# A change to a kernel

A Trainium2 kernel in raw Bass. Each change is traced through the code before it is run; then its result is given, and at the end why.

## The inputs

From the reference program:

~~~python
kernel_name = 'mk_xattn_seq_d2_seqx_r4_96f1b7'
~~~

The reference program's inputs, by name, type and shape:

~~~text
x: float32 [8, 256, 256]
ctx_1024: float32 [8, 256, 256]
L0_xattn_mmha_wq: float32 [256, 256]
L0_xattn_mmha_wq_b: float32 [256]
L0_xattn_mmha_wk: float32 [256, 256]
L0_xattn_mmha_wk_b: float32 [256]
L0_xattn_mmha_wv: float32 [256, 256]
L0_xattn_mmha_wv_b: float32 [256]
L0_xattn_mmha_wo: float32 [256, 256]
L0_xattn_mmha_wo_b: float32 [256]
L0_xattn_mha_wq: float32 [256, 256]
L0_xattn_mha_wq_b: float32 [256]
L0_xattn_mha_wk: float32 [256, 256]
L0_xattn_mha_wk_b: float32 [256]
L0_xattn_mha_wv: float32 [256, 256]
L0_xattn_mha_wv_b: float32 [256]
L0_xattn_mha_wo: float32 [256, 256]
L0_xattn_mha_wo_b: float32 [256]
L0_xattn_ln1_g: float32 [256]
L0_xattn_ln1_b: float32 [256]
L0_xattn_ln2_g: float32 [256]
L0_xattn_ln2_b: float32 [256]
L0_xattn_ln3_g: float32 [256]
L0_xattn_ln3_b: float32 [256]
L0_xattn_ffn_w1: float32 [256, 1024]
L0_xattn_ffn_b1: float32 [1024]
L0_xattn_ffn_w2: float32 [1024, 256]
L0_xattn_ffn_b2: float32 [256]
L1_xattn_sa_wq: float32 [256, 256]
L1_xattn_sa_bq: float32 [256]
L1_xattn_sa_wk: float32 [256, 256]
L1_xattn_sa_bk: float32 [256]
L1_xattn_sa_wv: float32 [256, 256]
L1_xattn_sa_bv: float32 [256]
L1_xattn_sa_wo: float32 [256, 256]
L1_xattn_sa_bo: float32 [256]
L1_xattn_ca_wq: float32 [256, 256]
L1_xattn_ca_bq: float32 [256]
L1_xattn_ca_wk: float32 [256, 256]
L1_xattn_ca_bk: float32 [256]
L1_xattn_ca_wv: float32 [256, 256]
L1_xattn_ca_bv: float32 [256]
L1_xattn_ca_wo: float32 [256, 256]
L1_xattn_ca_bo: float32 [256]
L1_xattn_ln1_g: float32 [256]
L1_xattn_ln1_b: float32 [256]
L1_xattn_ln2_g: float32 [256]
L1_xattn_ln2_b: float32 [256]
L1_xattn_ln3_g: float32 [256]
L1_xattn_ln3_b: float32 [256]
L1_xattn_router_w: float32 [256, 8]
L1_xattn_router_b: float32 [8]
L1_xattn_e_w1: float32 [8, 256, 1024]
L1_xattn_e_b1: float32 [8, 1024]
L1_xattn_e_w2: float32 [8, 1024, 256]
L1_xattn_e_b2: float32 [8, 256]
~~~

## The kernel

This version passes the check below. Parts that the changes do not touch are left out, as marked.

~~~python
from contextlib import ExitStack
import numpy as np
import concourse.bass as bass
from concourse import mybir
F32 = mybir.dt.float32
F32R = mybir.dt.float32r
BF16 = mybir.dt.bfloat16
U32 = mybir.dt.uint32
I32 = mybir.dt.int32
ALU = mybir.AluOpType
ACT = mybir.ActivationFunctionType
AX_X = mybir.AxisListType.X
P = 128
B, S, D = 8, 256, 256
H, DK = 16, 16
FF, E = 1024, 8
TILES = S // P
KC = D // P
FC = FF // P
HPC = H // KC
LANES = 4
TURNS = B // LANES
CALLS = 4
NCALL = CALLS * LANES
ALL_TILES = B * TILES
# ... lines 26 to 28 left out
GROUP = 256
GT = GROUP // P
TOP = 2
REGION = 2 * B * S
EXPERT_TILES = REGION // GROUP
SLOT_TILES = (TOP * B * S + E * (GROUP - 1)) // GROUP
assert SLOT_TILES % 2 == 1
# ... lines 36 to 42 stand in the diff
       "vector": {"max": 0.5, "q": 1.7, "k": 1.7, "wo": 1.2, "down": 2, "turn": 0.5, "out": 0.6, "ln": 1.3, "apply": 3, "router": 0.5},
       "gpsimd": {"T": 1, "ln": 1.4},
       "sync": {"ctx": 2, "q": 2, "k": 2, "shift": 1, "store": 1}}
MAX_PACE = 0.75
CAUSAL = (True, False, True, False)
def plan_slot(s):
    steps = []
    if 0 <= s - 3 < NCALL:
        c, lane = divmod(s - 3, LANES)
        steps += [(0.9, "weigh", lane, (c, 3)), (1.3, "out", lane, (c, 1)), (2.5, "turn", lane, c), (3.5, "out_T", lane, c), (5, "wo", lane, c)]
        if c == 1:
            steps += [(5.5, "ln", lane, FFN), (5.5, "apply", lane, FFN), (9.2, "T", lane, FFN)]
            steps += [(10.2 + j, "up", lane, j) for j in range(FC // 2)]
            steps += [(14.4, "down", lane, FFN)]
# ... lines 57 to 64 stand in the diff
        steps += [(25, "free", lane, "late") for lane in (2, 3)]
        steps += [(0, "load", lane, "early") for lane in (0, 1)]
    if s < NCALL:
        c, lane = divmod(s, LANES)
        if c == 0:
            steps += [(1, "ctx", lane, 0)]
        if s == 0:
            steps += [(0, "ln", lane, c), (0, "apply", lane, c)]
        steps += [(1.5, "T", lane, c), (4, "q", lane, c), (6.5, "k", lane, c), (9, "v", lane, c)]
    if s + 1 < NCALL and (s + 1) // LANES != 2:
        c, lane = divmod(s + 1, LANES)
        steps += [(5.5, "ln", lane, c), (5.5, "apply", lane, c)]
    if 0 <= s - 1 < NCALL:
        c, lane = divmod(s - 1, LANES)
        steps += [(MAX_PACE * h, "max", lane, (c, h)) for h in range(H)]
        steps += [(MAX_PACE * H + 1.4, "shift", lane, c)]
    if 0 <= s - 2 < NCALL:
        c, lane = divmod(s - 2, LANES)
        steps += [(h + 0.1, "head", lane, (c, h)) for h in range(H)]
        steps += [(4 * g + 5.6, "weigh", lane, (c, g)) for g in range(3)]
        steps += [(10.7, "out", lane, (c, 0))]
    return [(s * H + at, kind, lane, arg) for at, kind, lane, arg in steps]
STEPS = sorted((step for s in range(NCALL + 3) for step in plan_slot(s)), key=lambda step: step[0])
def count_steps():
    place, total = {}, {}
    for _, kind, lane, arg in STEPS:
# ... lines 91 to 96 left out
USES = {"ctx": 1, "T": 1, "q": 1, "k": 1, "v": 1, "shift": 1, "turn": 2, "out_T": 1, "wo": 1, "up": 1, "down": 1, "final_T": 1, "router": 1, "rank": 1}
def count_work():
    uses, n = {}, 0
    for _, kind, lane, arg in STEPS:
# ... lines 101 to 104 left out
WORK, WORK_TOTAL, WORK_PER_BANK = count_work()
def build(nc, t, out):
    with ExitStack() as ctx:
        def sb(name, shape, dt=F32):
            return ctx.enter_context(nc.sbuf_tensor(name, shape, dt))
        x_rows = nc.dram_tensor("x_rows", [B, S, D], F32).ap()
        slots_x = nc.dram_tensor("slots_x", [X_TILES * GROUP, D], F32).ap()
        ident = sb("ident", [P, P])
        minus_half = sb("minus_half", [P, TILES])
        eps = sb("eps", [P, TILES])
        top = sb("top", [P, ALL_TILES, E])
# ... lines 116 to 125 stand in the diff
        def ring(n, name, shape, dt=F32):
            return [sb(f"{name}{i}", shape, dt) for i in range(n)]
        def psum(name):
            return ctx.enter_context(nc.psum_tensor(name, [P, 512], F32))
        def sem(name):
            return ctx.enter_context(nc.semaphore(name))
        wq = [sb(f"wq{c}", [P, KC, D]) for c in range(CALLS)]
        wk = [sb(f"wk{c}", [P, KC, D]) for c in range(CALLS)]
        wv = [sb(f"wv{c}", [P, KC, D]) for c in range(CALLS)]
        wo = [sb(f"wo{c}", [P, KC, D]) for c in range(CALLS)]
        w1 = sb("w1", [P, KC, FF])
        w2 = sb("w2", [P, FC, D])
# ... lines 138 to 141 left out
        bo = sb("bo", [P, CALLS, D])
        b2 = sb("b2", [P, D])
# ... lines 144 to 146 left out
        post = {3: "L1_xattn_ln1", FINAL: "L1_xattn_ln2"}
        gain = {k: sb(f"gain_{k}", [P, D]) for k in post}
        shift = {k: sb(f"shift_{k}", [P, D]) for k in post}
# ... lines 150 to 152 left out
        x = ring(LANES, "x", [P, TILES, D])
        cT = ring(LANES, "cT", [P, KC, S])
# ... lines 155 to 157 left out
        ctx_in = ring(2, "ctx_in", [P, TILES, D])
        h = ring(2, "h", [P, TILES, D])
# ... lines 160 to 165 left out
        before = sb("before", [P, P], BF16)
# ... lines 167 to 170 left out
        index_f = sb("index_f", [P, TILES, TOP])
        chosen = [sb(f"chosen{i}", [P, TILES, E]) for i in range(TOP)]
        both = sb("both", [P, TILES * E], BF16)
# ... lines 174 to 180 stand in the diff
        probs = ring(8, "probs", [P, TILES * S])
        inv_sum = sb("inv_sum", [P, TILES, H])
        o = sb("o", [P, TILES, D])
# ... lines 184 to 189 left out
        centred = sb("centred", [P, TILES, D])
# ... lines 191 to 202 left out
        x_in = [sem(f"x_in{i}") for i in range(LANES)]
# ... lines 204 to 228 left out
        x_ready = sem("x_ready")
        hidden_ready = sem("hidden_ready")
        final_T_ready = sem("final_T_ready")
# ... lines 232 to 241 stand in the diff
            return it * TOTAL[kind] + PLACE[kind, lane, arg] + 1
        def filled(it, kind, lane, arg, j=0):
            return it * WORK_TOTAL + WORK[kind, lane, arg, j][0] + 1
        def bank(kind, lane, arg, j=0):
            return work[WORK[kind, lane, arg, j][1]]
        def freed(kind, lane, arg, j=0):
            return work_free[WORK[kind, lane, arg, j][1]]
        def bank_uses(it, kind, lane, arg, j=0):
            _, b, k = WORK[kind, lane, arg, j]
# ... lines 251 to 253 left out
        def run(it, step, lag):
            own = [(at + lag.get(kind, 0), kind, lane, arg) for at, kind, lane, arg in STEPS if kind in step]
            for _, kind, lane, arg in sorted(own, key=lambda one: one[0]):
                step[kind](it, lane, arg)
# ... lines 258 to 262 left out
        SCATTER = 16 * TOP * TILES
# ... lines 264 to 270 left out
        def _(sp):
# ... lines 272 to 288 left out
            sp.dma_start(slots_x[E * REGION:E * REGION + GROUP, :].rearrange("(g p) d -> p g d", p=P), zeros[:].unsqueeze(1).to_broadcast([P, GT, D])).then_inc(zeroed, 16)
            def stack_q(it, lane, c):
                buf = (c * LANES + lane) % 3
                sp.wait_ge(q_hi_ready, nth(it, "q", lane, c))
                for half in range(KC):
                    for row in (0, 2 * DK):
                        at = half * 64 + row
                        sp.dma_start(q_stack[buf][at:at + DK].bitcast(F32), q_hi[:, half, :].bitcast(F32)).then_inc(stacked[buf], 16)
                rows = q_stack[buf][3 * DK:3 * DK + 65:64].bitcast(F32)
                sp.dma_start(rows, zeros[0:2].unsqueeze(1).to_broadcast([2, HPC, S])).then_inc(stacked[buf], 16)
                sp.wait_ge(q_lo_ready, nth(it, "q", lane, c))
                for half in range(KC):
                    at = half * 64 + DK
                    sp.dma_start(q_stack[buf][at:at + DK].bitcast(F32), q_lo[:, half, :].bitcast(F32)).then_inc(stacked[buf], 16)
            def stack_k(it, lane, c):
                buf = (c * LANES + lane) % 3
                sp.wait_ge(k_hi_ready, nth(it, "k", lane, c))
                for half in range(KC):
                    for row in (0, DK):
                        at = half * 64 + row
                        sp.dma_start(k_stack[buf][at:at + DK].bitcast(F32), k_hi[:, half, :].bitcast(F32)).then_inc(stacked[buf], 16)
                sp.wait_ge(k_lo_ready, nth(it, "k", lane, c))
                for half in range(KC):
                    at = half * 64 + 2 * DK
                    sp.dma_start(k_stack[buf][at:at + DK].bitcast(F32), k_lo[:, half, :].bitcast(F32)).then_inc(stacked[buf], 16)
            def stack_shift(it, lane, c):
                sp.wait_ge(shift_T_ready, nth(it, "shift", lane, c))
# ... lines 316 to 318 left out
            def next_context(it, lane, _):
                sp.wait_ge(ctx_T_ready, nth(it, "ctx", lane, 0))
# ... lines 321 to 324 left out
            def store(it, lane, _):
                sp.wait_ge(work_full, filled(it, "final_T", lane, FINAL))
                sp.dma_start(rows_of(x_rows, it, lane), x[lane][:]).then_inc(stored, 16)
            def load(it, lane, when):
                if when == "late":
                    sp.wait_ge(x_free[lane - 2], it + FREE_AT_FIRST)
                    load_x(it, lane)
                else:
                    sp.wait_ge(scattered[lane], SCATTER * (it + 1))
# ... lines 334 to 337 left out
            for lane in (0, 1):
                sp.wait_ge(x_in[lane], 16 * (TURNS + 1))
            for lane in range(LANES):
                sp.wait_ge(scattered[lane], SCATTER * TURNS)
            for i in range(2):
                sp.wait_ge(ctx_loaded[i], 16 * (2 * TURNS + 1))
        @block.gpsimd
        def _(pool):
# ... lines 346 to 354 left out
            pool.iota(next_slot[:], pattern=[[REGION, E]], base=0, channel_multiplier=0, allow_small_or_imprecise_dtypes=True)
# ... lines 356 to 360 left out
            for m in (ident, ident_b):
# ... lines 362 to 366 left out
            pool.sem_inc(consts, 1)
            def inverse_root(it, lane, stage):
                pool.wait_ge(var_ready, nth(it, "ln", lane, stage))
                pool.tensor_tensor(var_eps[:], mean_var[:, :, 1], eps[:], ALU.add)
                pool.drain()
                pool.tensor_tensor(rstd[:], var_eps[:], minus_half[:], ALU.pow).then_inc(rstd_ready, 1)
            pool.wait_ge(loaded_rows, 16 * FIRST_ROWS)
            def add_bias(it, lane, stage):
                if stage == 1 and lane == 0:
                    pool.wait_ge(loaded_rest, 16 * REST_ROWS)
                pool.wait_ge(work_full, filled(it, "T", lane, stage))
# ... lines 378 to 385 stand in the diff
                    for j in range(TOP):
                        pool.indirect_dma_start(slots_x, bass.IndirectOffsetOnAxis(ap=slots[lane][:, j, i:i + 1], axis=0), x[lane][:, i, :], None).then_inc(scattered[lane], 16)
            def free_x(it, lane, _):
                pool.wait_ge(scattered[lane], SCATTER * (it + 1))
                pool.sem_inc(x_free[lane - 2], 1)
            with pool.Fori(0, TURNS) as it:
                run(it, {"ln": inverse_root, "T": add_bias, "scatter": scatter, "free": free_x}, LAG["gpsimd"])
        @block.tensor
        def _(pe):
# ... lines 395 to 401 stand in the diff
                return bank(kind, lane, arg, j)
            def transpose_rows(dst, src):
                for k in range(KC):
                    for i in range(TILES):
                        last = pe.transpose(dst[:, k * S + i * P:k * S + (i + 1) * P], src[:, i, k * P:(k + 1) * P], ident[:])
                return last
            def ctx_T(it, lane, _):
                pe.wait_ge(ctx_loaded[lane % 2], 16 * (it * 2 + lane // 2 + 1))
                transpose_rows(take(it, "ctx", lane, 0), ctx_in[lane % 2]).then_inc(work_full, 1)
# ... lines 411 to 428 left out
            def project_k(it, lane, c):
                if not CAUSAL[c]:
                    pe.wait_ge(ctx_T_ready, nth(it, "ctx", lane, 0))
# ... lines 432 to 455 left out
            def shift_T(it, lane, c):
# ... lines 457 to 478 left out
            def weigh_values(it, lane, arg):
                c, g = arg
                n = c * LANES + lane
                dst, at = pv[g // 2], (g % 2) * S
# ... lines 483 to 494 left out
            def turn(it, lane, c):
                n = c * LANES + lane
                for i in range(2):
                    pe.wait_ge(u_ready[i], call(it, n) + 1 + FREE_AT_FIRST)
                for qt in range(TILES):
                    dst = take(it, "turn", lane, c, qt)
                    for g in range(H // 4):
                        last = pe.transpose(dst[:, g * P:(g + 1) * P], u[n % 2][:, g, qt * P:(qt + 1) * P], ident[:])
                    last.then_inc(work_full, 1)
            def out_T(it, lane, c):
                pe.wait_ge(o_ready, nth(it, "turn", lane, c))
                transpose_rows(take(it, "out_T", lane, c), o).then_inc(work_full, 1)
            def out_project(it, lane, c):
                pe.wait_ge(oT_ready, nth(it, "out_T", lane, c))
                project_rows(it, "wo", lane, c, wo[c], oT, KC)
            def final_T(it, lane, stage):
                pe.wait_ge(h_ready, nth(it, "ln", lane, stage))
                transpose_rows(take(it, "final_T", lane, stage), x[lane]).then_inc(work_full, 1)
            def router(it, lane, stage):
                pe.wait_ge(final_T_ready, nth(it, "final_T", lane, stage))
# ... lines 515 to 524 left out
            def up(it, lane, j):
# ... lines 526 to 534 left out
            def down(it, lane, _):
                pe.wait_ge(hidden_ready, nth(it, "up", lane, FC // 2 - 1))
# ... lines 537 to 542 left out
        def _(act):
# ... lines 544 to 561 left out
            for k, name in post.items():
                act.dma_start(gain[k][:], t[name + "_g"].partition_broadcast(P)).then_inc(loaded_rest, 16)
                act.dma_start(shift[k][:], t[name + "_b"].partition_broadcast(P)).then_inc(loaded_rest, 16)
# ... lines 565 to 570 left out
            def ctx_T(it, lane, _):
                act.wait_ge(work_full, filled(it, "ctx", lane, 0))
                act.activation(cT[lane][:].rearrange("p k s -> p (k s)"), bank("ctx", lane, 0)[:], ACT.Copy).then_inc(freed("ctx", lane, 0), 1)
                act.drain()
                act.sem_inc(ctx_T_ready, 1)
            def rows_T(it, lane, stage):
# ... lines 577 to 587 left out
                act.sem_inc(hT_ready, 1)
            def final_T(it, lane, stage):
                act.wait_ge(work_full, filled(it, "final_T", lane, stage))
# ... lines 591 to 604 stand in the diff
                    for half in range(KC):
                        last = act.activation(dst[:, half, :], bank(kind, lane, c)[:, half * S:(half + 1) * S], ACT.Identity, bias=bias[:, c, half:half + 1])
                    last.then_inc(ready, 1)
                return step
            def shift_T(it, lane, c):
                act.wait_ge(work_full, filled(it, "shift", lane, c))
                act.activation(neg_max_T[:], bank("shift", lane, c)[0:H, 0:S], ACT.Copy).then_inc(shift_T_ready, 1)
                act.drain()
                act.sem_inc(freed("shift", lane, c), 1)
            def values(it, lane, c):
                act.wait_ge(work_full, filled(it, "v", lane, c))
                act.activation(v[(c * LANES + lane) % 3][:, :, :, 0:DK], bank("v", lane, c)[:].rearrange("p (t h d) -> p t h d", t=TILES, d=DK), ACT.Copy).then_inc(freed("v", lane, c), 1)
                act.drain()
                act.sem_inc(v_ready, 1)
            def out_T(it, lane, c):
                act.wait_ge(work_full, filled(it, "out_T", lane, c))
                for k in range(KC):
                    last = act.activation(oT[:, k, :], bank("out_T", lane, c)[:, k * S:(k + 1) * S], ACT.Identity, bias=bv[:, c, k:k + 1])
                last.then_inc(oT_ready, 1)
                act.drain()
                act.sem_inc(freed("out_T", lane, c), 1)
            def up(it, lane, j):
                act.wait_ge(work_full, filled(it, "up", lane, j))
                for m in range(2):
                    f = 2 * j + m
                    act.activation(hidden[:, f, :], bank("up", lane, j)[:, m * S:(m + 1) * S], ACT.Relu, bias=b1[:, f:f + 1])
                act.drain()
                act.sem_inc(freed("up", lane, j), 1)
                act.sem_inc(hidden_ready, 1)
            def exps(it, lane, arg):
                c, hd = arg
                n = c * LANES + lane
                width = S + P if CAUSAL[c] else TILES * S
                act.wait_ge(s2_full, call(it, n) * H + hd + 1)
                if hd % 4 == 0:
                    act.wait_ge(weighed[hd // 4 % 2], call(it, n) * 2 + hd // 8 + FREE_AT_FIRST)
# ... lines 641 to 647 stand in the diff
                dve.memset(k_stack[i][:].bitcast(F32), 1.0)
                dve.memset(q_stack[i][:].bitcast(F32), 0.0)
            dve.drain()
# ... lines 651 to 661 left out
            def norm(it, lane, stage):
# ... lines 663 to 671 left out
                dve.sem_inc(var_ready, 1)
# ... lines 673 to 686 left out
            def lo_part(kind, hi, dst, bias, hi_ready, ready):
                def step(it, lane, c):
                    if c == 1 and lane == 0:
                        dve.wait_ge(loaded_rest, 16 * REST_ROWS)
                    dve.wait_ge(hi_ready, nth(it, kind, lane, c))
                    for half in range(KC):
                        dve.scalar_tensor_tensor(out=dst[:, half, :], in0=bank(kind, lane, c)[:, half * S:(half + 1) * S], scalar=bias[:, c, half:half + 1],
                                                 in1=hi[:, half, :].bitcast(F32), op0=ALU.add, op1=ALU.subtract)
                    dve.drain()
                    dve.sem_inc(ready, 1)
                    dve.sem_inc(freed(kind, lane, c), 1)
# ... lines 698 to 714 left out
            def normalise(it, lane, c):
                for qt in range(TILES):
                    dve.wait_ge(work_full, filled(it, "turn", lane, c, qt))
# ... lines 718 to 720 left out
                    dve.tensor_tensor(o[:, qt, :].rearrange("p (h d) -> p h d", d=DK), src[:, :, 0:DK],
                                      inv_sum[:, qt, :].unsqueeze(2).to_broadcast([P, H, DK]), ALU.mult).then_inc(freed("turn", lane, c, qt), 1)
                dve.drain()
                dve.sem_inc(o_ready, 1)
            def residual(it, kind, lane, arg, stage):
# ... lines 726 to 729 left out
                dve.sem_inc(freed(kind, lane, arg), 1)
            def choose(it, lane, stage):
                dve.wait_ge(work_full, filled(it, "router", lane, stage))
                src = bank("router", lane, stage)[:, 0:TILES * E].rearrange("p (t e) -> p t e", e=E)
                dve.tensor_tensor(logits[:], src, router_b[:].unsqueeze(1).to_broadcast([P, TILES, E]), ALU.add).then_inc(freed("router", lane, stage), 1)
# ... lines 735 to 740 left out
                dve.tensor_copy(top[:, bass.ds((it * LANES + lane) * TILES, TILES), :], ordered[:])
# ... lines 742 to 745 left out
                for i in range(TOP):
                    dve.tensor_tensor(chosen[i][:], iota_e[:].unsqueeze(1).to_broadcast(wide), index_f[:, :, i:i + 1].to_broadcast(wide), ALU.is_equal)
                dve.drain()
                dve.tensor_tensor(both[:].rearrange("p (t e) -> p t e", e=E), chosen[0][:], chosen[1][:], ALU.add).then_inc(both_ready, 1)
            def give_slots(it, lane, stage):
                dve.wait_ge(work_full, filled(it, "rank", lane, stage))
                src = bank("rank", lane, stage)[:, 0:2 * TILES * E].rearrange("p (w t e) -> p w t e", w=2, e=E)
                for i in range(TILES):
                    dve.tensor_tensor(slot_e[:, i, :], src[:, 0, i, :], next_slot[:], ALU.add)
                    dve.drain()
                    dve.tensor_tensor(next_slot[:], src[:, 1, i, :], next_slot[:], ALU.add)
                    dve.drain()
                dve.sem_inc(freed("rank", lane, stage), 1)
                for i in range(TOP):
                    dve.tensor_tensor(slot_chosen[i][:], chosen[i][:], slot_e[:], ALU.mult)
                dve.drain()
                for i in range(TOP):
# ... lines 763 to 770 stand in the diff
                              "max": row_max, "out": copy_out, "turn": normalise,
                              "wo": lambda it, lane, c: residual(it, "wo", lane, c, c),
                              "down": lambda it, lane, _: residual(it, "down", lane, FFN, FFN),
                          "router": choose, "rank": give_slots}, LAG["vector"])
def count_residuals():
    place, n = {}, 0
    for _, kind, lane, arg in STEPS:
        if kind in ("wo", "down"):
            place[kind, lane, arg] = n
# ... lines 780 to 786 stand in the diff
        def two(name, shape, dt=F32):
            return [sb(f"{name}{i}", shape, dt) for i in range(2)]
        def sem(name):
            return ctx.enter_context(nc.semaphore(name))
        x_all = sb("x_all", [P, ALL_TILES, D])
        b1 = sb("e_b1", [P, E, FC])
        gain = sb("ln3_gain", [P, D])
        shift = sb("ln3_shift", [P, D])
# ... lines 795 to 800 stand in the diff
        past = sb("past", [P, PLACES, E])
        tiles_past = sb("tiles_past", [P, PLACES, E])
        passed = sb("passed", [P, PLACES])
        start = sb("start", [P, PLACES])
        source_f = sb("source_f", [P, PLACES])
        tile_expert = sb("tile_expert", [P, PLACES], I32)
        tile_source = sb("tile_source", [P, PLACES], I32)
# ... lines 808 to 819 left out
        w2 = sb("e_w2", [P, FC, D])
        w1_hi, w1_lo = two("e_w1_hi", [P, KC, FF], F32R), two("e_w1_lo", [P, KC, FF], F32R)
        w2_hi, w2_lo = two("e_w2_hi", [P, FC, D], F32R), two("e_w2_lo", [P, FC, D], F32R)
        b1_e = two("e_b1_", [P, FC])
        b2_e = two("e_b2_", [P, D])
        rows = two("rows", [P, GT, D])
        rows_hi, rows_lo = two("rows_hi", [P, KC, GROUP], F32R), two("rows_lo", [P, KC, GROUP], F32R)
        hidden = sb("e_hidden", [P, FC, GROUP])
        hidden_hi, hidden_lo = two("e_hidden_hi", [P, FC, GROUP], F32R), two("e_hidden_lo", [P, FC, GROUP], F32R)
        result = two("result", [P, GT, D])
        GOT = 4
        got = [sb(f"got{i}", [P, TOP, TILES, D]) for i in range(GOT)]
# ... lines 832 to 835 left out
        centred = sb("centred_e", [P, TILES, D])
        y = two("e_y", [P, TILES, D])
        bank = [ctx.enter_context(nc.psum_tensor(f"moe{i}", [P, 512], F32)) for i in range(8)]
        up_bank, down_bank, turn_bank = bank[0:4], bank[4:6], bank[6:8]
        slots_y = nc.dram_tensor("slots_y", [SLOT_TILES * GROUP, D], F32).ap()
        x_tiles = slots_x.rearrange("(s g p) d -> p (s g) d", p=P, g=GT)
        y_tiles = slots_y.rearrange("(s g p) d -> p (s g) d", p=P, g=GT)
        gate = sem("gate")
# ... lines 844 to 849 stand in the diff
        w1_loaded, w2_loaded = sem("w1_loaded"), sem("w2_loaded")
        b2_loaded = [sem(f"b2_loaded{i}") for i in range(2)]
        rows_loaded = [sem(f"rows_loaded{i}") for i in range(2)]
# ... lines 853 to 855 left out
        w2_lo_ready = sem("w2_lo_ready")
# ... lines 857 to 859 left out
        up_full = sem("up_full")
# ... lines 861 to 864 left out
        down_full = sem("down_full")
# ... lines 866 to 873 left out
        QUARTERS = FC // 2
# ... lines 875 to 877 left out
        def _(sp):
# ... lines 879 to 882 left out
            def expert(s):
                return sp.value_load(tile_expert[0:1, bass.ds(s, 1)], min_val=0, max_val=E - 1)
            def source(s):
                return sp.value_load(tile_source[0:1, bass.ds(s, 1)], min_val=0, max_val=E * EXPERT_TILES)
            def fetch_first(e):
                sp.dma_start(w1[:], w1_rows[:, bass.ds(e * KC, KC), :]).then_inc(w1_loaded, 16)
            def fetch_second(e):
                sp.dma_start(w2[:], w2_rows[:, bass.ds(e * FC, FC), :]).then_inc(w2_loaded, 16)
            def fetch_bias(e, i):
                sp.dma_start(b2_e[i][:].unsqueeze(1), t["L1_xattn_e_b2"][bass.ds(e, 1), :].partition_broadcast(P)).then_inc(b2_loaded[i], 16)
            def fetch_rows(at, i):
                sp.dma_start(rows[i][:], x_tiles[:, bass.ds(at * GT, GT), :]).then_inc(rows_loaded[i], 16)
            def write(s, i):
                sp.wait_ge(result_ready, s + 1)
                sp.dma_start(y_tiles[:, bass.ds(s * GT, GT), :], result[i][:]).then_inc(written[i], 16)
            sp.wait_ge(tiles_known, 1)
            e0, e1 = expert(0), expert(1)
            fetch_first(e0)
# ... lines 901 to 907 stand in the diff
            fetch_first(e1)
            sp.wait_ge(w2_lo_ready, QUARTERS)
            fetch_second(e1)
            fetch_bias(e1, 1)
            sp.dma_start(x_all[:], x_rows.rearrange("b (t p) d -> p (b t) d", p=P)).then_inc(x_loaded, 16)
            sp.dma_start(gain[:], t["L1_xattn_ln3_g"].partition_broadcast(P)).then_inc(small, 16)
            sp.dma_start(shift[:], t["L1_xattn_ln3_b"].partition_broadcast(P)).then_inc(small, 16)
            def step(n, i, e, at):
                sp.wait_ge(rows_T_full, n + 1)
                fetch_rows(at, i)
                sp.wait_ge(w1_lo_ready, (n + 2) * QUARTERS)
# ... lines 919 to 938 stand in the diff
                sp.wait_ge(rows_loaded[i], 16 * (PAIRS + 2 - i))
            out_rows = out.rearrange("b (t p) d -> p (b t) d", p=P)
# ... lines 941 to 946 left out
        def _(pool):
# ... lines 948 to 950 left out
            pool.sem_inc(made, 1)
            def second_high(s, i):
                pool.wait_ge(w2_loaded, 16 * (s + 1))
                pool.sem_inc(gate, 1)
# ... lines 955 to 966 stand in the diff
            def inverse_root(b):
                pool.wait_ge(var_ready, b + 1)
                pool.tensor_tensor(rstd[:], var_eps[:], minus_half[:], ALU.pow).then_inc(rstd_ready, 1)
            for b in range(B):
                if b >= GOT:
                    pool.wait_ge(summed, b - GOT + 1)
                for m in range(TILES):
                    for j in range(TOP):
                        at = j * ALL_TILES + b * TILES + m
                        pool.indirect_dma_start(got[b % GOT][:, j, m, :], None, slots_y, bass.IndirectOffsetOnAxis(ap=result_slot[:, at:at + 1], axis=0)).then_inc(gathered[b], 16)
# ... lines 977 to 980 left out
        def _(pe):
            def turn(n, i, nth):
                pe.wait_ge(rows_loaded[i], 16 * nth)
                for k in range(KC):
                    for m in range(GT):
                        last = pe.transpose(turn_bank[i][:, k * GROUP + m * P:k * GROUP + (m + 1) * P], rows[i][:, m, k * P:(k + 1) * P], ident[:])
                last.then_inc(rows_T_full, 1)
# ... lines 988 to 991 left out
            def up(n, i):
                pe.wait_ge(rows_lo_ready, n + 1)
                for q in range(QUARTERS):
                    pe.wait_ge(w1_lo_ready, n * QUARTERS + q + 1)
                    if not isinstance(n, int):
                        pe.wait_ge(hidden_ready, (n - 1) * QUARTERS + q + 1)
                    for m in range(2):
                        f = 2 * q + m
                        for k in range(KC):
                            last = pair_products(up_bank[q][:, m * GROUP:(m + 1) * GROUP], [w[i][:, k, f * P:(f + 1) * P] for w in (w1_hi, w1_lo)],
                                                 [r[i][:, k, :] for r in (rows_hi, rows_lo)], k == 0, k == KC - 1)
                    last.then_inc(up_full, 1)
            def down(n, i):
                for m in range(GT):
                    for f in range(FC):
                        if m == 0 and f % 2 == 0:
                            pe.wait_ge(w2_lo_ready, n * QUARTERS + f // 2 + 1)
                            pe.wait_ge(hidden_lo_ready, n * QUARTERS + f // 2 + 1)
                        last = pair_products(down_bank[i][:, m * D:(m + 1) * D], [h[i][:, f, m * P:(m + 1) * P] for h in (hidden_hi, hidden_lo)],
                                             [w[i][:, f, :] for w in (w2_hi, w2_lo)], f == 0, f == FC - 1)
# ... lines 1012 to 1022 stand in the diff
        def _(act):
            def first_high(s, i, q):
                if q == 0:
# ... lines 1026 to 1034 stand in the diff
                    if not isinstance(n, int):
                        act.wait_ge(hidden_lo_ready, (n - 1) * QUARTERS + q + 1)
                    act.wait_ge(up_full, n * QUARTERS + q + 1)
                    for m in range(2):
                        f = 2 * q + m
                        last = act.activation(hidden[:, f, :], up_bank[q][:, m * GROUP:(m + 1) * GROUP], ACT.Gelu, bias=b1_e[i][:, f:f + 1])
# ... lines 1041 to 1052 stand in the diff
                    step(j * 2 + 2 - i, i)
        @block.vector
        def _(dve):
# ... lines 1056 to 1061 stand in the diff
            then(dve.tensor_scalar(tiles_i[:], counts[:], float(GROUP - 1), None, ALU.add))
            then(dve.tensor_scalar(tiles_i[:], tiles_i[:], GROUP.bit_length() - 1, None, ALU.logical_shift_right))
            dve.tensor_copy(tiles_f[:], tiles_i[:])
            then(dve.tensor_copy(ends[0][:], tiles_i[:]))
            at = 0
            for step in (1, 2, 4):
                dve.tensor_copy(ends[1 - at][:, 0:step], ends[at][:, 0:step])
                then(dve.tensor_tensor(ends[1 - at][:, step:], ends[at][:, step:], ends[at][:, :-step], ALU.add))
                at = 1 - at
            end = ends[at]
            then(dve.tensor_tensor(past[:], end[:].unsqueeze(1).to_broadcast([P, PLACES, E]), iota_s[:].unsqueeze(2).to_broadcast([P, PLACES, E]), ALU.is_le))
            dve.tensor_tensor(tiles_past[:], past[:], tiles_f[:].unsqueeze(1).to_broadcast([P, PLACES, E]), ALU.mult)
            then(dve.tensor_reduce(passed[:], past[:], AX_X, ALU.add))
            dve.tensor_reduce(start[:], tiles_past[:], AX_X, ALU.add)
            dve.tensor_scalar(tile_expert[:], passed[:], float(E - 1), None, ALU.min)
            then(dve.scalar_tensor_tensor(out=source_f[:], in0=passed[:], scalar=float(EXPERT_TILES), in1=iota_s[:], op0=ALU.mult, op1=ALU.add))
            then(dve.tensor_tensor(source_f[:], source_f[:], start[:], ALU.subtract))
            then(dve.tensor_scalar(tile_source[:], source_f[:], float(E * EXPERT_TILES), None, ALU.min))
            dve.sem_inc(tiles_known, 1)
            def fetch_bias(s, i):
                e = dve.value_load(tile_expert[0:1, bass.ds(s, 1)], min_val=0, max_val=E - 1)
                dve.tensor_copy(b1_e[i][:].unsqueeze(1), b1[:, bass.ds(e, 1), :]).then_inc(b1_ready, 1)
            def first_low(s, i, q):
                dve.wait_ge(w1_hi_ready, s * QUARTERS + q + 1)
                cols = slice(q * 2 * P, (q + 1) * 2 * P)
                dve.tensor_tensor(w1_lo[i][:, :, cols], w1[:, :, cols], w1_hi[i][:, :, cols].bitcast(F32), ALU.subtract).then_inc(w1_lo_ready, 1)
            def second_low(s, i, q):
                dve.wait_ge(w2_hi_ready, s * QUARTERS + q + 1)
                dve.tensor_tensor(w2_lo[i][:, 2 * q:2 * q + 2, :], w2[:, 2 * q:2 * q + 2, :], w2_hi[i][:, 2 * q:2 * q + 2, :].bitcast(F32), ALU.subtract).then_inc(w2_lo_ready, 1)
            def rows_low(n, i):
                dve.wait_ge(rows_hi_ready, n + 1)
                dve.tensor_tensor(rows_lo[i][:].rearrange("p k g -> p (k g)"), turn_bank[i][:], rows_hi[i][:].bitcast(F32).rearrange("p k g -> p (k g)"), ALU.subtract).then_inc(rows_lo_ready, 1)
            def hidden_low(n, i, q):
                dve.wait_ge(hidden_hi_ready, n * QUARTERS + q + 1)
                dve.tensor_tensor(hidden_lo[i][:, 2 * q:2 * q + 2, :], hidden[:, 2 * q:2 * q + 2, :], hidden_hi[i][:, 2 * q:2 * q + 2, :].bitcast(F32), ALU.subtract).then_inc(hidden_lo_ready, 1)
            def add_bias(n, i, nth):
                dve.wait_ge(b2_loaded[i], 16 * nth)
                dve.wait_ge(written[i], 16 * nth)
                dve.wait_ge(down_full, n + 1)
                dve.tensor_tensor(result[i][:], down_bank[i][:].rearrange("p (g d) -> p g d", g=GT), b2_e[i][:].unsqueeze(1).to_broadcast([P, GT, D]), ALU.add).then_inc(result_ready, 1)
            def shares():
                dve.wait_ge(exps, 1)
                then(dve.tensor_reduce(total[:], gap[:], AX_X, ALU.add))
                then(dve.reciprocal(total[:], total[:]))
                then(dve.tensor_tensor(gap[:, :, 0:TOP], gap[:, :, 0:TOP], total[:].unsqueeze(2).to_broadcast([P, ALL_TILES, TOP]), ALU.mult))
                dve.tensor_tensor(ratio[:], gap[:, :, 1], gap[:, :, 0], ALU.subtract).then_inc(gaps, 1)
                dve.wait_ge(exps, 2)
                then(dve.tensor_scalar(total[:], ratio[:], 1.0, None, ALU.add))
                then(dve.reciprocal(share[:, :, 0], total[:]))
                then(dve.tensor_tensor(share[:, :, 1], ratio[:], share[:, :, 0], ALU.mult))
            def result_places():
                dve.tensor_copy(picked_f[:], slot_of[:].rearrange("p j t -> p (j t)"))
                then(dve.tensor_scalar(expert_i[:], slot_of[:].rearrange("p j t -> p (j t)"), REGION.bit_length() - 1, None, ALU.logical_shift_right))
                dve.tensor_copy(expert_f[:], expert_i[:])
                then(dve.tensor_tensor(moved[:], end[:], tiles_f[:], ALU.subtract))
                then(dve.scalar_tensor_tensor(out=moved[:], in0=iota_e[:], scalar=-float(EXPERT_TILES), in1=moved[:], op0=ALU.mult, op1=ALU.add))
                shape = [P, picks, E]
                then(dve.tensor_tensor(is_expert[:], expert_f[:].unsqueeze(2).to_broadcast(shape), iota_e[:].unsqueeze(1).to_broadcast(shape), ALU.is_equal))
                then(dve.tensor_tensor(is_expert[:], is_expert[:], moved[:].unsqueeze(1).to_broadcast(shape), ALU.mult))
                then(dve.tensor_reduce(expert_f[:], is_expert[:], AX_X, ALU.add))
# ... lines 1122 to 1152 stand in the diff
            for b in range(B):
                rows_b = range(b * TILES, (b + 1) * TILES)
                dve.wait_ge(gathered[b], 16 * TOP * TILES)
                for j in range(TOP):
# ... lines 1157 to 1160 left out
                    then(last)
                for m in rows_b:
                    last = dve.bn_stats(stats[:, m - b * TILES, :], x_all[:, m, :])
                then(last)
                for m in range(TILES):
                    last = dve.bn_aggr(mean_var[:, m, :], stats[:, m, :])
                then(last)
# ... lines 1168 to 1170 left out
                then(last)
# ... lines 1172 to 1174 left out
                for m in range(TILES):
                    last = dve.scalar_tensor_tensor(out=y[b % 2][:, m, :], in0=centred[:, m, :], scalar=rstd[:, m:m + 1], in1=shift[:], op0=ALU.mult, op1=ALU.add)
# ... lines 1177 to 1192 left out
~~~

## The check

Each version is built for the chip and then run in the instruction-level simulator with its race detector on. The run must end, and the outputs must be finite and agree with the reference within bounds. A version can fail by a data race, a semaphore race, a deadlock, NaN or inf, wrong values, a read of memory that it has not written, or a refusal by the build. The simulator fills memory that was never written with NaN and refuses most reads of bytes that still belong to an earlier tile.

## Change 1, to the kernel above

~~~diff
--- before.py
+++ after.py
@@ -36,7 +36,6 @@
 PAIRS = SLOT_TILES // 2
 PLACES = SLOT_TILES + 2
 X_TILES = E * EXPERT_TILES + 1
-TAILS_AT_FIRST = 16 * E
 WRITTEN_AT_FIRST = 16
 FFN, FINAL = "ffn", "final"
 LAG = {"scalar": {"ctx": 1, "T": 0.5, "q": 1, "k": 1, "v": 1, "out_T": 0.5, "up": 0.7, "head": 0.3, "shift": 0.5, "final_T": 0.5},
@@ -57,8 +56,6 @@
         elif c == CALLS - 1:
             steps += [(5.5, "ln", lane, FINAL), (5.5, "apply", lane, FINAL), (12, "store", lane, FINAL), (12, "final_T", lane, FINAL),
                       (14.4, "router", lane, FINAL), (19, "rank", lane, FINAL), (21, "scatter", lane, FINAL)]
-            if lane == LANES - 1:
-                steps += [(24, "tails", lane, FINAL)]
     if s in (0, 1):
         steps += [(8, "load", s + 2, "late")]
     if s == NCALL + 2:
@@ -116,10 +113,9 @@
         slot_of = sb("slot_of", [P, TOP, ALL_TILES], U32)
         next_slot = sb("next_slot", [P, E])
         zeros = sb("zeros", [P, S])
-        tails_zeroed = ctx.enter_context(nc.semaphore("tails_zeroed"))
-        attention_part(nc, t, x_rows, slots_x, zeros, tails_zeroed, ident, minus_half, eps, top, slot_of, next_slot)
-        moe_part(nc, t, out, x_rows, slots_x, tails_zeroed, ident, minus_half, top, slot_of, next_slot)
-def attention_part(nc, t, x_rows, slots_x, zeros, tails_zeroed, ident, minus_half, eps, top, slot_of, next_slot):
+        attention_part(nc, t, x_rows, slots_x, zeros, ident, minus_half, eps, top, slot_of, next_slot)
+        moe_part(nc, t, out, x_rows, slots_x, zeros, ident, minus_half, top, slot_of, next_slot)
+def attention_part(nc, t, x_rows, slots_x, zeros, ident, minus_half, eps, top, slot_of, next_slot):
     with ExitStack() as ctx:
         def sb(name, shape, dt=F32):
             return ctx.enter_context(nc.sbuf_tensor(name, shape, dt))
@@ -174,7 +170,6 @@
         slot_e = sb("slot_e", [P, TILES, E])
         slot_chosen = [sb(f"slot_chosen{i}", [P, TILES, E]) for i in range(TOP)]
         slot_f = sb("slot_f", [P, TOP, TILES])
-        free_slot = sb("free_slot", [P, E], I32)
         slots = [sb(f"slots{i}", [P, TOP, TILES], U32) for i in range(LANES)]
         neg_max = sb("neg_max", [P, TILES, H])
         neg_max_T = sb("neg_max_T", [H, S], F32R)
@@ -232,10 +227,8 @@
         both_ready = sem("both_ready")
         slots_ready = sem("slots_ready")
         scattered = [sem(f"scattered{i}") for i in range(LANES)]
+        x_free = [sem(f"x_free{i}") for i in range(2)]
         zeroed = sem("zeroed")
-        x_free = [sem(f"x_free{i}") for i in range(2)]
-        counted = sem("counted")
-        tails_gate = sem("tails_gate")
         gate = sem("scatter_gate")
         stored = sem("stored")
         def nth(it, kind, lane, arg):
@@ -378,8 +371,6 @@
                 row = b2[:] if stage == FFN else bo[:, stage, :]
                 pool.tensor_tensor(x[lane][:], x[lane][:], row.unsqueeze(1).to_broadcast([P, TILES, D]), ALU.add).then_inc(x_biased, 1)
             def scatter(it, lane, stage):
-                if lane == 0:
-                    pool.wait_ge(tails_zeroed, 16 * E * it + TAILS_AT_FIRST)
                 pool.wait_ge(slots_ready, nth(it, "rank", lane, stage))
                 pool.sem_inc(gate, 1)
                 for i in range(TILES):
@@ -395,7 +386,6 @@
             for free in (*x_free, *work_free, *s1_free, *u_ready, *weighed):
                 pe.sem_inc(free, FREE_AT_FIRST)
             pe.sem_inc(probs_ready, len(s2))
-            pe.sem_inc(tails_zeroed, TAILS_AT_FIRST)
             pe.wait_ge(consts, 1)
             def take(it, kind, lane, arg, j=0):
                 pe.wait_ge(freed(kind, lane, arg, j), bank_uses(it, kind, lane, arg, j))
@@ -591,14 +581,6 @@
                 act.activation(hT[lane % 2][:].rearrange("p k s -> p (k s)"), bank("final_T", lane, stage)[:], ACT.Copy).then_inc(final_T_ready, 1)
                 act.drain()
                 act.sem_inc(freed("final_T", lane, stage), 1)
-            def tails(it, lane, _):
-                for i in range(LANES):
-                    act.wait_ge(scattered[i], SCATTER * (it + 1))
-                act.wait_ge(counted, it + 1)
-                act.sem_inc(tails_gate, 1)
-                for e in range(E):
-                    at = act.value_load(free_slot[0:1, e:e + 1], min_val=0, max_val=E * REGION - GROUP)
-                    act.dma_start(slots_x[bass.ds(at, GROUP), :].rearrange("(g p) d -> p g d", p=P), zeros[:].unsqueeze(1).to_broadcast([P, GT, D])).then_inc(tails_zeroed, 16)
             def hi_part(kind, dst, bias, ready):
                 def step(it, lane, c):
                     act.wait_ge(work_full, filled(it, kind, lane, c))
@@ -641,7 +623,7 @@
                 act.activation(probs[hd % 8][:, 0:width], s2[hd % 2][:, 0:width], ACT.Exp, scale=SCALE).then_inc(probs_ready, 1)
             with act.Fori(0, TURNS) as it:
                 run(it, {"ctx": ctx_T, "v": values, "T": rows_T, "q": hi_part("q", q_hi, bq, q_hi_ready), "k": hi_part("k", k_hi, bk, k_hi_ready),
-                              "shift": shift_T, "head": exps, "out_T": out_T, "up": up, "final_T": final_T, "tails": tails}, LAG["scalar"])
+                              "shift": shift_T, "head": exps, "out_T": out_T, "up": up, "final_T": final_T}, LAG["scalar"])
         @block.vector
         def _(dve):
             for i in range(2):
@@ -763,8 +745,6 @@
                     dve.tensor_reduce(slot_f[:, i, :], slot_chosen[i][:], AX_X, ALU.add)
                 dve.drain()
                 dve.tensor_copy(slots[lane][:], slot_f[:]).then_inc(slots_ready, 1)
-                if lane == LANES - 1:
-                    dve.tensor_copy(free_slot[:], next_slot[:]).then_inc(counted, 1)
                 dve.tensor_copy(slot_of[:, :, bass.ds((it * LANES + lane) * TILES, TILES)], slot_f[:])
             with dve.Fori(0, TURNS) as it:
                 run(it, {"ln": norm, "apply": apply_norm, "q": lo_part("q", q_hi, q_lo, bq, q_hi_ready, q_lo_ready), "k": lo_part("k", k_hi, k_lo, bk, k_hi_ready, k_lo_ready),
@@ -780,7 +760,7 @@
             n += 1
     return place
 X_PLACE = count_residuals()
-def moe_part(nc, t, out, x_rows, slots_x, tails_zeroed, ident, minus_half, top, slot_of, next_slot):
+def moe_part(nc, t, out, x_rows, slots_x, zeros, ident, minus_half, top, slot_of, next_slot):
     with ExitStack() as ctx:
         def sb(name, shape, dt=F32):
             return ctx.enter_context(nc.sbuf_tensor(name, shape, dt))
@@ -795,6 +775,7 @@
         iota_e = sb("iota_e", [P, E])
         iota_s = sb("iota_s", [P, PLACES])
         counts = sb("counts", [P, E])
+        free_slot = sb("free_slot", [P, E], I32)
         tiles_i = sb("tiles_i", [P, E], I32)
         tiles_f = sb("tiles_f", [P, E])
         ends = [sb(f"ends{i}", [P, E]) for i in range(2)]
@@ -844,6 +825,8 @@
         small = sem("small_loaded")
         x_loaded = sem("x_loaded")
         made = sem("made")
+        counted = sem("counted")
+        tails_zeroed = sem("tails_zeroed")
         gaps, exps = sem("gaps"), sem("exps")
         tiles_known = sem("tiles_known")
         results_known = sem("results_known")
@@ -901,7 +884,7 @@
             fetch_second(e0)
             fetch_bias(e0, 0)
             at0, at1 = source(0), source(1)
-            sp.wait_ge(tails_zeroed, 16 * E * TURNS + TAILS_AT_FIRST)
+            sp.wait_ge(tails_zeroed, 16 * E)
             fetch_rows(at0, 0)
             fetch_rows(at1, 1)
             sp.wait_ge(w1_lo_ready, QUARTERS)
@@ -919,20 +902,18 @@
                 fetch_first(e)
             e2, at2 = expert(2), source(2)
             step(0, 0, e2, at2)
-            sp.wait_ge(w2_lo_ready, 2 * QUARTERS)
-            fetch_second(e2)
             with sp.Fori(0, PAIRS) as j:
                 for i in (1, 0):
                     n = j * 2 + 2 - i
                     e, next_e, at = expert(n + 2), expert(n + 1), source(n + 2)
                     step(n, i, e, at)
+                    sp.wait_ge(w2_lo_ready, (n + 1) * QUARTERS)
+                    fetch_second(next_e)
                     write(n - 1, 1 - i)
                     fetch_bias(next_e, 1 - i)
-                    sp.wait_ge(w2_lo_ready, (n + 2) * QUARTERS)
-                    fetch_second(e)
             write(last_tile, 0)
             sp.wait_ge(w1_loaded, 16 * (SLOT_TILES + 2))
-            sp.wait_ge(w2_loaded, 16 * (SLOT_TILES + 2))
+            sp.wait_ge(w2_loaded, 16 * (SLOT_TILES + 1))
             sp.wait_ge(b2_loaded[0], 16 * (PAIRS + 1))
             sp.wait_ge(b2_loaded[1], 16 * (PAIRS + 1))
             for i in range(2):
@@ -955,12 +936,11 @@
                 for q in range(QUARTERS):
                     pool.tensor_copy(w2_hi[i][:, 2 * q:2 * q + 2, :], w2[:, 2 * q:2 * q + 2, :]).then_inc(w2_hi_ready, 1)
             second_high(0, 0)
-            second_high(1, 1)
             with pool.Fori(0, PAIRS) as j:
                 for i in (1, 0):
                     n = j * 2 + 2 - i
-                    pool.wait_ge(down_full, n)
-                    second_high(n + 1, 1 - i)
+                    pool.wait_ge(up_full, n * QUARTERS + 1)
+                    second_high(n, i)
             for i in range(2):
                 pool.wait_ge(written[i], 16 * (PAIRS + 1 - i) + WRITTEN_AT_FIRST)
             pool.wait_ge(results_known, 1)
@@ -1012,11 +992,12 @@
                 last.then_inc(down_full, 1)
             turn(0, 0, 1)
             up(0, 0)
+            turn(1, 1, 1)
             with pe.Fori(0, PAIRS) as j:
                 for i in (1, 0):
                     n = j * 2 + 2 - i
-                    turn(n, i, j + 2 - i)
                     up(n, i)
+                    turn(n + 1, 1 - i, j + 2)
                     down(n - 1, 1 - i)
             down(last_tile, 0)
         @block.scalar
@@ -1026,9 +1007,10 @@
                     act.wait_ge(w1_loaded, 16 * (s + 1))
                 cols = slice(q * 2 * P, (q + 1) * 2 * P)
                 act.activation(w1_hi[i][:, :, cols], w1[:, :, cols], ACT.Copy).then_inc(w1_hi_ready, 1)
-            def step(n, i):
+            def rows_high(n, i):
                 act.wait_ge(rows_T_full, n + 1)
                 act.activation(rows_hi[i][:].rearrange("p k g -> p (k g)"), turn_bank[i][:], ACT.Copy).then_inc(rows_hi_ready, 1)
+            def step(n, i):
                 act.wait_ge(b1_ready, n + 1)
                 for q in range(QUARTERS):
                     first_high(n + 1, 1 - i, q)
@@ -1041,12 +1023,18 @@
                     last.then_inc(hidden_ready, 1)
                     act.drain()
                     act.activation(hidden_hi[i][:, 2 * q:2 * q + 2, :], hidden[:, 2 * q:2 * q + 2, :], ACT.Copy).then_inc(hidden_hi_ready, 1)
+                rows_high(n + 1, 1 - i)
+            act.wait_ge(counted, 1)
+            for e in range(E):
+                at = act.value_load(free_slot[0:1, e:e + 1], min_val=0, max_val=E * REGION - GROUP)
+                act.dma_start(slots_x[bass.ds(at, GROUP), :].rearrange("(g p) d -> p g d", p=P), zeros[:].unsqueeze(1).to_broadcast([P, GT, D])).then_inc(tails_zeroed, 16)
             act.wait_ge(gaps, 1)
             act.activation(gap[:].rearrange("p t e -> p (t e)"), gap[:].rearrange("p t e -> p (t e)"), ACT.Exp).then_inc(exps, 1)
             for q in range(QUARTERS):
                 first_high(0, 0, q)
             act.wait_ge(gaps, 2)
             act.activation(ratio[:], ratio[:], ACT.Exp).then_inc(exps, 1)
+            rows_high(0, 0)
             step(0, 0)
             with act.Fori(0, PAIRS) as j:
                 for i in (1, 0):
@@ -1056,6 +1044,8 @@
             def then(_):
                 dve.drain()
             wide = [P, ALL_TILES, E]
+            then(dve.tensor_copy(free_slot[:], next_slot[:]))
+            dve.sem_inc(counted, 1)
             dve.tensor_tensor(gap[:], top[:], top[:, :, 0:1].to_broadcast(wide), ALU.subtract).then_inc(gaps, 1)
             dve.wait_ge(made, 1)
             then(dve.scalar_tensor_tensor(out=counts[:], in0=iota_e[:], scalar=-float(REGION), in1=next_slot[:], op0=ALU.mult, op1=ALU.add))
@@ -1122,31 +1112,28 @@
                 then(dve.scalar_tensor_tensor(out=result_slot[:], in0=expert_f[:], scalar=float(GROUP), in1=picked_f[:], op0=ALU.mult, op1=ALU.add))
                 dve.sem_inc(results_known, 1)
             def step(n, i):
-                rows_low(n, i)
-                fetch_bias(n + 1, 1 - i)
                 for q in range(QUARTERS):
                     first_low(n + 1, 1 - i, q)
                     hidden_low(n, i, q)
+                rows_low(n + 1, 1 - i)
+                for q in range(QUARTERS):
+                    second_low(n, i, q)
+                fetch_bias(n + 1, 1 - i)
             for i in range(2):
                 dve.sem_inc(written[i], WRITTEN_AT_FIRST)
             dve.wait_ge(small, 16)
             fetch_bias(0, 0)
             for q in range(QUARTERS):
                 first_low(0, 0, q)
+            rows_low(0, 0)
             shares()
-            for q in range(QUARTERS):
-                second_low(0, 0, q)
             step(0, 0)
-            for q in range(QUARTERS):
-                second_low(1, 1, q)
             result_places()
             with dve.Fori(0, PAIRS) as j:
                 for i in (1, 0):
                     n = j * 2 + 2 - i
                     step(n, i)
                     add_bias(n - 1, 1 - i, j + 1)
-                    for q in range(QUARTERS):
-                        second_low(n + 1, 1 - i, q)
             add_bias(last_tile, 0, PAIRS + 1)
             dve.wait_ge(small, 16 * SMALL_LOADS)
             dve.wait_ge(x_loaded, 16)
~~~

### Trace

1. Inventory, in diff order.
- `TAILS_AT_FIRST` and the `"tails"` step leave the plan. `tails_zeroed` leaves the outer scope, and `zeros` is passed to `moe_part` instead.
- In attention, `free_slot`, `counted` and `tails_gate` go, and `x_free` is declared earlier. The scatter wait on `tails_zeroed`, the PE seed of it, ACT's `tails` and DVE's copy to `free_slot` go.
- In moe, `free_slot`, `counted` and `tails_zeroed` are new. SP waits `16 * E`.
- SP: `w2` fetches move one tile later (`(n + 1) * QUARTERS`, `next_e`), and the final count is `SLOT_TILES + 1`.
- Pool: `second_high(n, i)` behind `up_full`.
- PE: `turn` runs one tile ahead, between `up` and `down`.
- ACT: `rows_high` is split from `step`. Eight tail DMAs and `rows_high(0, 0)` join the prologue.
- DVE: a `free_slot` copy, `rows_low` one ahead, `second_low` inside `step`, and `rows_low(0, 0)` before `shares()`.

2. Constants. `SLOT_TILES = (4096 + 2040) // 256 = 23`, `PAIRS = 11`, `PLACES = 25`, `QUARTERS = 4`. Loop tiles are n = 1..22.

3. Tail zeroing. Could a zero block land on a row still being scattered? Attention's SP ends with `sp.wait_ge(scattered[lane], SCATTER * TURNS)` for every lane, so all rows have landed before that block ends. The scatter-side wait guarded scatters against the previous turn's zeros; those zeros no longer exist. In moe, DVE does `then(dve.tensor_copy(free_slot[:], next_slot[:]))`, which drains, then `sem_inc(counted, 1)`; ACT waits `counted` 1 before `value_load`. `next_slot` is float values copied to I32. The eight DMAs add 8*16 = 128 = `16 * E`, which is the value SP awaits before `fetch_rows`. Each expert gets at most 2048 rows of a 4096-row region, so the eight 256-row blocks are disjoint. The waits cover this.

4. Rows and transposes, middle trips. Does `turn(n + 1, 1 - i)` overwrite `turn_bank[1 - i]` too early? Its last readers are `rows_high(n - 1)` and `rows_low(n - 1)`. `up(n)` precedes it on PE and waits `rows_lo_ready` n + 1; the subtraction in turn waited on `rows_hi_ready`. Both readers are done. `rows_hi[1 - i]` is rewritten after `rows_T_full` reaches n + 2, which follows `up(n)` on PE (matmuls complete in program order, per the Trainium skill's page on TensorE), so `up(n - 1)` has finished reading it.

5. Row load counts. Turn 2 waits `rows_loaded[0]` 32: the initial load plus step 0. Turn 3 waits `rows_loaded[1]` 32: the initial load plus step 1. Last trip, j = 10, n = 22: `turn(23, 1, 12)` waits 192; buffer 1 is filled initially and at n = 1, 3, .., 21, twelve times. SP's closing counts of 13 and 12 loads also match.

6. Weight buffers. `first_high(n + 1, 1 - i)` writes `w1_hi[1 - i]`, last read by `up(n - 1)`. ACT passed `rows_high(n)` at the end of the previous step, with `rows_T_full` n + 1, whose transpose follows `up(n - 1)`. For w2, `second_high(n, i)` waits `up_full` 4n + 1; PE reaches `up(n)` after `down(n - 2)`, the last reader of `w2_hi[i]`. Loads of `w2`: e0, e1, then 22 in the loop, total 24 = `SLOT_TILES + 1`. The load at n = 1 waits `w2_lo_ready` 8, from `second_low(1)`, and brings tile 2.

7. `b1_e[1 - i]` is rewritten by `fetch_bias(n + 1, 1 - i)` after DVE waited `hidden_hi_ready` for tile n, whose ACT work follows every Gelu of tile n - 1. No conflict.

8. Now the prologue, where two engines got new waits. DVE in order:
 - `tensor_tensor(gap[:], ...).then_inc(gaps, 1)`: gaps = 1.
 - tile counting, `tiles_known`.
 - `dve.wait_ge(small, 16)`, `fetch_bias(0, 0)`, then `first_low(0, 0, q)` for four q, on `w1_hi_ready` 1..4.
 - `rows_low(0, 0)`: `dve.wait_ge(rows_hi_ready, 1)`.
 - only afterwards `shares()`, which holds `dve.tensor_tensor(ratio[:], ...).then_inc(gaps, 1)`, giving gaps = 2.

9. ACT in order:
 - counted, eight DMAs.
 - `act.wait_ge(gaps, 1)`, Exp, exps = 1.
 - four `first_high(0, 0, q)`, `w1_hi_ready` = 4.
 - `act.wait_ge(gaps, 2)`.
 - Exp of `ratio`, exps = 2.
 - `rows_high(0, 0)`, whose activation carries the printed `.then_inc(rows_hi_ready, 1)`.

10. Do these form a cycle? DVE stands at `rows_hi_ready >= 1` with gaps = 1. ACT stands at `gaps >= 2` with `rows_hi_ready` = 0. The second `gaps` increment lies after DVE's wait, and the `rows_hi_ready` increment lies after ACT's wait. Could another increment open it? The printed producers are one per semaphore at these places, and `rows_low(n, i)` counting n + 1 leaves no room for a seed on `rows_hi_ready`. A seed in omitted lines would contradict that count.

11. Did the earlier version have the same cycle? There `shares()` came before `step(0, 0)`, and rows_low sat inside that step, so gaps reached 2 before DVE needed rows_hi. The move of `rows_low(0, 0)` ahead of `shares()`, with `rows_high(0, 0)` placed after the gaps wait, creates it.

12. Who else stalls? PE finishes `turn(0, 0, 1)` and waits in `up(0, 0)` for `rows_lo_ready` 1. SP can fetch e1, then waits `w2_lo_ready` 4, which DVE would give in `step(0, 0)`. Pool finishes `second_high(0, 0)` and waits `up_full` 5. None of them can raise gaps or `rows_hi_ready`.

13. Weighing. Steps 3 to 7 found no race in the steady state or the counts. The ACT/DVE cycle is independent of timing and data and is met before the first up product, so the kernel should stop there with no output written.

Verdict before the run: it deadlocks (chance of passing: 3 in 100).

### Result

The version deadlocked.

~~~text
DeadlockException: Deadlock detected!
simulate(): machine quiescent with 9 timeline(s) still parked — deadlock:
  Core 0: DVE waits for ACT, ACT waits for DVE.
  The program has branches, so an instruction said to be still to come may never run.
  Core 0: DVE is stuck at I-11721 (TensorTensor, kernel.py:1083): rows_hi_ready (Sem182) is 0 and must be >= 1. ACT I-11510 (Activation, kernel.py:1012) would add 1, but comes 1 instruction after I-11508, where ACT is stuck; 3 more instructions would add to it.
  Core 0: ACT is stuck at I-11508 (Activation, kernel.py:1036): gaps (Sem167) is 1 and must be >= 2. DVE I-11729 (TensorTensor, kernel.py:1097) would add 1, but comes 7 instructions after I-11721, where DVE is stuck.
  Core 0: PL is stuck at I-12314 (FusedRegOps, just before kernel.py:937): up_full (Sem184) is 0 and must be >= 5. PE I-10999 (Matmult, kernel.py:970) would add 1, but comes 12 instructions after I-10987, where PE is stuck; 11 more instructions would add to it.
  Core 0: PE is stuck at I-10987 (EventSemaphore, just before kernel.py:970): rows_lo_ready (Sem183) is 0 and must be >= 1. DVE I-11721 (TensorTensor, kernel.py:1083) would add 1, but DVE is stuck at it; 3 more instructions would add to it.
  Core 0: SP is stuck at I-12288 (FusedRegOps, just before kernel.py:873): w2_lo_ready (Sem180) i
~~~

## Trying a fix

Step 10 found it: DVE holds at `rows_hi_ready` 0 of 1, ACT at `gaps` 1 of 2. PE and Pool wait downstream; SP's entry is cut. `rows_high(0, 0)` must precede ACT's second `gaps` wait; moving that call keeps the early `rows_low(0, 0)` the change wanted.

~~~diff
--- before.py
+++ after.py
@@ -1033,7 +1033,7 @@
             for q in range(QUARTERS):
                 first_high(0, 0, q)
+            rows_high(0, 0)
             act.wait_ge(gaps, 2)
             act.activation(ratio[:], ratio[:], ACT.Exp).then_inc(exps, 1)
-            rows_high(0, 0)
             step(0, 0)
             with act.Fori(0, PAIRS) as j:
~~~

`rows_high(0, 0)` then needs only `rows_T_full` 1, from a transpose whose row load waits on the eight zeroing DMAs, all issued earlier on ACT. DVE passes `rows_low(0, 0)`, enters `shares()`, finds `exps` at 1 and raises `gaps` to 2, which frees ACT. No count or buffer changes. The remaining risk is a fault in the loop that the deadlock hid; the recounted weight, row and bias loads agree with their waits. Chance of passing: 88 in 100.

The patched version passed the check.

The run confirms the repair: the prologue ends and the loop behind it passes too, as one program (not run on a chip). It cures the cycle and keeps `rows_low(0, 0)` early. In exchange, ACT's Exp of `ratio` now waits behind the first rows' transpose. "`rows_high(0, 0)` must precede" is too strong: step 11's order, `shares()` before `rows_low`, breaks the cycle too.

## Why change 1 failed

The deciding order stands in the code: each engine goes through its own stream in order, and both waits preceded the increments that the other engine needed. The Trainium skill's overview says that engines have separate streams synchronised only through semaphores, and its debugging page lists unsatisfiable semaphore waits as a cause of hangs. A chip would therefore hang as well (not run).

The trace in hindsight. The forecast was right. Steps 8 to 10 decided it, and the message confirms them. Step 12's stalls of PE and Pool match too; SP's entry names `w2_lo_ready` as step 12 does, and is cut before its counts. Step 10's exclusion of a seed rested partly on left-out lines; the zero value of `rows_hi_ready` in the message settles it. Step 3 rests on the attention block ending before the expert part starts, which the printed lines do not show. The failing run stopped before the steady state, so it says nothing on steps 4 to 7; the patched version, with the same loops, passed the check, which reported no fault there.

To carry over. When a step that waits is moved ahead of other code on one engine, list the increments inside that code and check that no other engine must wait for one of them, directly or through further engines, before it can supply what the moved step needs.
